# A change to a kernel

A Trainium2 kernel in raw Bass. Each change is traced through the code before it is run; then its result is given, and at the end why.

## The inputs

The reference program's inputs, by name, type and shape:

~~~text
x: float32 [4, 512, 512]
fside_BxS2xS2_0: float32 [4, 512, 512]
ctx_1024: float32 [4, 512, 256]
L0_attn_q_weight: float32 [512, 512]
L0_attn_k_weight: float32 [512, 512]
L0_attn_v_weight: float32 [512, 512]
L0_attn_o_weight: float32 [512, 512]
L0_attn_q_bias: float32 [512]
L0_attn_k_bias: float32 [512]
L0_attn_v_bias: float32 [512]
L0_attn_o_bias: float32 [512]
L0_ffn_router_w: float32 [8, 512]
L0_ffn_w1: float32 [2048, 512]
L0_ffn_b1: float32 [2048]
L0_ffn_w2: float32 [512, 2048]
L0_ffn_b2: float32 [512]
~~~

## The kernel

This version passes the check below. Parts that the changes do not touch are left out, as marked.

~~~python
from contextlib import ExitStack
import concourse.bass as bass
from concourse import mybir
F32, BF16, F16, U32 = mybir.dt.float32, mybir.dt.bfloat16, mybir.dt.float16, mybir.dt.uint32
ALU, ACT, AX = mybir.AluOpType, mybir.ActivationFunctionType, mybir.AxisListType
RMAX = bass.bass_isa.ReduceOp.max
P = 128
B, S, D = 4, 512, 512
T = B * S
NT = T // P
CT = D // P
HEADS, DH = 32, 16
# ... lines 13 to 19 left out
ROUND = 12582912.0
# ... lines 21 to 27 left out
FT = FF // P
FFH = D // 2
EPS = 1e-6
Q8 = 127.0
RING = 4
# ... lines 33 to 39 left out
class Own:
    def __init__(self, eng, sem):
        self.eng, self.sem, self.n = eng, sem, 0
    def __call__(self, ins):
        self.n += 1
        ins.then_inc(self.sem, 1)
        self.eng.wait_ge(self.sem, self.n)
def decoder_kernel(nc, x, fside, ctxw, wq, wk, wv, wo, wt, brows, router, w1, b1, w2, b2, out):
    ctx = ExitStack()
    with ctx:
        def sb(name, shape, dt=F32):
            return ctx.enter_context(nc.sbuf_tensor(name, shape, dt))
        def sem(name):
            return ctx.enter_context(nc.semaphore(name))
# ... lines 54 to 59 stand in the diff
        QTF = slab[2][:, 0:4096].bitcast(BF16)
        XF = [slab[3][:, 1024 * n:1024 * n + 1024] for n in range(1, 4)]
        SPLIT = slab[3][:, 4096:7168].bitcast(F16).rearrange("p (r s t) -> p r s t", r=3, s=2)
        WT3 = slab[3][:, 0:6144].rearrange("p (m i o) -> p m i o", m=3, i=CT)
        WR = slab[4][:, 0:4096].rearrange("p (r o d) -> p r o d", r=2, o=CT)
        WI = slab[4][:, 4096:6144].bitcast(BF16).rearrange("p (r o d) -> p r o d", r=2, o=CT)
        WTMP = slab[4][:, 6144:8192].rearrange("p (o d) -> p o d", o=CT)
        V = slab[4][:, :].rearrange("p (b g k c) -> p b g k c", b=B, g=NG, k=KB)
        DGI = slab[2][:, 5120:7168].rearrange("p (m d) -> p m d", d=D)
        DGS = slab[2][:, 4096:5120].rearrange("p (m d) -> p m d", d=D)
        SWI = slab[3][:, 6144:7680].rearrange("p (m d) -> p m d", d=D)
        CBP = slab[3][:, 0:768].bitcast(BF16).rearrange("p (m d) -> p m d", d=D)
# ... lines 72 to 77 left out
        CTX = slab[1][:, :].rearrange("p (g q) -> p g q", q=S)
        H2 = slab[1][:, :].rearrange("p (t d) -> p t d", d=D)
        DIN = (D, FFH)
        def tiles(n, lo, width, dt=F32):
            a = slab[n][:, lo:lo + (width * 4 if dt == F32 else width * 2)]
            a = a if dt == F32 else a.bitcast(dt)
            return a.rearrange("p (t d) -> p t d", t=4)
# ... lines 85 to 90 stand in the diff
            return (n // 2) % 2
        def batch(n):
            return 2 * (n % 2) + n // 4
        def width(n):
            return DIN[layer(n)]
        OWN_SLAB = (2, 4)
        LW = [[tiles(3, 4096 * c + 2048 * a, DIN[a]) for a in range(2)] for c in range(2)]
        LA = [tiles(3, 4096 * c + 3072, FFH) for c in range(2)]
        LXQ = [[tiles(m, 0, w, BF16) for w in DIN] for m in OWN_SLAB]
# ... lines 100 to 109 stand in the diff
        WRAW2 = slab[1][:, :].rearrange("p (o f) -> p o f", o=CT)
        def halves(ap, n):
            return ap.bitcast(F16).rearrange("p (s n f) -> p s n f", s=2, n=n)
        W1T, W2T = halves(slab[3][:, :], CT), halves(slab[4][:, :], FT)
        XG = slab[2][:, 0:4096].rearrange("p (t d) -> p t d", d=D)
        XGT = halves(slab[2][:, 4096:8192], CT)
        HID = [halves(slab[n][:, :], FT) for n in range(2)]
        SPREAD = slab[4][:, 0:DH * P]
# ... lines 118 to 124 stand in the diff
        identf, ones = sb("identf", [P, P]), sb("ones", [P, P])
        identb = sb("identb", [P, P], BF16)
        LWM = [HB[:, 0], HB[:, 1]]
        CXS = HB[:, 0:2]
        VST = HB[:, 2:4].rearrange("p r (k h c) -> p r k h c", k=KB, h=GH)
        stats = sb("stats", [P, NT, 6])
        mv = sb("mv", [P, NT, 2])
        ve, rstd, half = sb("ve", [P, NT]), sb("rstd", [P, NT]), sb("half", [P, NT])
        sw, swi, wamax = sb("sw", [P, 4, CT]), sb("swi", [P, 4, CT]), sb("wamax", [P, CT])
        brow = sb("brow", [4, D])
        hot = sb("hot", [P, S], BF16)
        PARTS = 3 * NC // B
        COMB, GROUP = HB[0:8, 0, 0:64].bitcast(BF16), HB[0:4, 0, 128:256]
        small = {n: sb(n, [P, CT * NC]) for n in ("mx", "mn", "cbias", "cmax", "ind", "pw", "inv", "pws", "sc")}
        tm, tmaxb, s0, s0i = sb("tm", [P, NC]), sb("tmaxb", [P, NC]), sb("s0", [P, NC]), sb("s0i", [P, NC])
        s0col = sb("s0col", [P, NT])
        AQ = sb("AQ", [P, 2, CT, NC])
# ... lines 142 to 145 left out
        MT = SWV[0:32, 0:128].bitcast(F16).rearrange("p (a q) -> p a q", a=2)
        rnd = sb("rnd", [P, 4])
        below = rnd[:, 2:4]
        bound, bounds, qk_scale = sb("bound", [P, 4]), sb("bounds", [P, 4]), sb("qk_scale", [P, 4])
        lr, ls, lsi = sb("lr", [P, CT]), sb("ls", [P, CT]), sb("lsi", [P, CT])
        roots = small["mx"][:, 2 * CT:4 * CT].rearrange("p (a i) -> p a i", a=2)
# ... lines 152 to 158 stand in the diff
            for d in shape:
                n *= d
            words = n if dt != BF16 else n // 2
            a = wbf[:, at[0]:at[0] + words]
            at[0] += words
# ... lines 164 to 186 left out
        RWRAW = route(D)
        LGT = route(S)
        assert at[0] <= 4096
        b1col = sb("b1col", [P, FT])
# ... lines 191 to 199 left out
        PS = ctx.enter_context(nc.psum_tensor("PS", [P, 8, 512], F32))
# ... lines 201 to 208 left out
        def bc(ap):
            return ap.unsqueeze(2).broadcast_to([P, ap.shape[1], CHUNK])
# ... lines 211 to 220 left out
        x_in = [sem(f"x_in{b}") for b in range(B)]
        w_in = [sem(f"w_in{m}") for m in range(4)]
        b_in, wt_in, dgi_ready, hot_ready, swi_ready, swi_out = (
            sem(n) for n in ("b_in", "wt_in", "dgi_ready", "hot_ready", "swi_ready", "swi_out"))
        hot_mm, dgo_ready = sem("hot_mm"), sem("dgo_ready")
        dve_own, pool_own = sem("dve_own"), sem("pool_own")
        consts = sem("consts")
        sw_ready, w_scaled, wi_ready, wb_tr, wb_out = (
            sem(n) for n in ("sw_ready", "w_scaled", "wi_ready", "wb_tr", "wb_out"))
        ve_ready, rstd_ready, rows_ready, rows_tr, rows_out = (
            sem(n) for n in ("ve_ready", "rstd_ready", "rows_ready", "rows_tr", "rows_out"))
        tm_ready, tmax_ready, qs_ready, q_dve, q_act, q_step = (
            sem(n) for n in ("tm_ready", "tmax_ready", "qs_ready", "q_dve", "q_act", "q_step"))
        cbt_ready, dg_ready, swrow_ready, cb_ready, cbp_ready, ab_ready = (
            sem(n) for n in ("cbt_ready", "dg_ready", "swrow_ready", "cb_ready", "cbp_ready", "ab_ready"))
        qk_mm, qk_scaled, qk_h, qk_l = (sem(n) for n in ("qk_mm", "qk_scaled", "qk_h", "qk_l"))
        bound_ready, bounds_ready, scale_ready, kp_ready, identh_ready = (
            sem(n) for n in ("bound_ready", "bounds_ready", "scale_ready", "kp_ready", "identh_ready"))
        split_out = [sem(f"split_out{r}") for r in range(3)]
        v_mm, v_scaled = sem("v_mm"), sem("v_scaled")
        qk_in = [sem(f"qk_in{r}") for r in range(RING)]
        s_ready, s_free, ms_ready, mt_ready, mt_copied = (
            sem(n) for n in ("s_ready", "s_free", "ms_ready", "mt_ready", "mt_copied"))
        mrow_in = [sem("mrow_in0"), sem("mrow_in1")]
        st_ready, probs, vst_ready, pv_done, cx_copied = (
            sem(n) for n in ("st_ready", "probs", "vst_ready", "pv_done", "cx_copied"))
        cx_out = [sem("cx_out0"), sem("cx_out1")]
        den_in = [sem("den_in0"), sem("den_in1")]
        rd_ready, rb_mm = sem("rd_ready"), sem("rb_mm")
# ... lines 250 to 259 stand in the diff
            sem(n) for n in ("lgt_ready", "logit_tr", "wt_tr", "wt_out", "rwt_ready", "logit_mm", "lg_ready", "lg_exp"))
        oh_ready, cum_ready, any_ready, rank_ready, dest_ready, meta_out, meta_in = (
            sem(n) for n in ("oh_ready", "cum_ready", "any_ready", "rank_ready", "dest_ready", "meta_out", "meta_in"))
        sid_ready, xg_zero = sem("sid_ready"), sem("xg_zero")
        xg_in = [sem(f"xg_in{t}") for t in range(ST)]
        sq_ready, b1_ready, f_mm, f_sum, f_top, f_scales, wt_lo, x_lo, gelu_done, hid_lo = (
            sem(n) for n in ("sq_ready", "b1_ready", "f_mm", "f_sum", "f_top", "f_scales", "wt_lo", "x_lo", "gelu_done", "hid_lo"))
        f1_mm, gelu_out, f2_mm, y_ready, y_out = (sem(n) for n in ("f1_mm", "gelu_out", "f2_mm", "y_ready", "y_out"))
# ... lines 268 to 279 left out
        SBANKS = (0, 2)
# ... lines 281 to 303 left out
        def _(sp):
            weights = (wq, wk, wv, wo)
            def load_w(m):
                sp.dma_start(WR[:, m % 2], weights[m].rearrange("(o p) d -> p o d", p=P)).then_inc(w_in[m], 16)
            def load_x(b):
                sp.dma_start(X[:, 4 * b:4 * b + 4], x[b].rearrange("(t p) d -> p t d", p=P)).then_inc(x_in[b], 16)
# ... lines 310 to 321 left out
            def load_qk(i, r):
                for a in range(2):
                    for m, dst in enumerate((QP, KP)):
                        src = QKS[m][:, bass.ds(i, 1), DH * a:DH * a + DH].rearrange("s i j h q -> j (s i) (h q)")
                        sp.dma_start(dst[LOW * a:LOW * a + MROW, r].rearrange("p h q -> p (h q)"),
# ... lines 327 to 352 left out
            def send_context(i, r):
                sp.wait_ge(cx_copied, i + 1)
                g = (i - r % 2) // 2 if isinstance(i, int) else (i - r % 2) * S
                for h in range(GH):
                    p0 = 64 * (r % 2) + DH * h
                    dst = CTX[p0:p0 + DH, g] if isinstance(i, int) else slab[1][p0:p0 + DH, bass.ds((i - r % 2) * (S // 2), S)]
                    sp.dma_start(dst, CXS[32 * h:32 * h + DH, r % 2]).then_inc(cx_out[r % 2], 16)
# ... lines 360 to 374 left out
                sp.wait_ge(c, 5 * 16 * (NI // 2))
            sp.dma_start(DENS[ROWS_A:P], DEN[ROWS_A:P]).then_inc(den_in[1], 16)
            sp.wait_ge(pv_done, KB * NI)
            for n in range(LSTEPS):
                if n >= 4:
# ... lines 380 to 385 stand in the diff
            sp.wait_ge(x2_done, 3)
            sp.dma_start(WRAW1, w1.rearrange("(j p) d -> p j d", p=P)).then_inc(w1_in, 16)
            for k, b in enumerate((0, 2, 1, 3)):
                sp.wait_ge(x2_done, k + 1)
                sp.dma_start(out[b].rearrange("(t p) d -> p t d", p=P), X[:, 4 * b:4 * b + 4]).then_inc(x2_out, 16)
# ... lines 391 to 398 left out
        def _(pool):
            own = Own(pool, pool_own)
            own(nc.gpsimd.memset(identf[:, :], 0.0))
            nc.gpsimd.affine_select(out=identf[:, :], in_=identf[:, :], compare_op=ALU.not_equal, fill=1.0, base=0,
                                    pattern=[[-1, P]], channel_multiplier=1).then_inc(consts, 1)
            own(nc.gpsimd.memset(half[:, :], -0.5))
            nc.gpsimd.memset(ones[:, :], 1.0).then_inc(consts, 1)
            own(nc.gpsimd.memset(rnd[:, 0:1], ROUND))
            nc.gpsimd.memset(rnd[:, 1:2], -ROUND).then_inc(consts, 1)
            def diagonal(dst, scale, signal):
                nc.gpsimd.tensor_tensor(dst.rearrange("p (o q) -> p o q", q=P),
                                        identf[:, :].unsqueeze(1).broadcast_to([P, CT, P]),
                                        scale.unsqueeze(2).broadcast_to([P, CT, P]), ALU.mult).then_inc(signal, 1)
# ... lines 412 to 419 left out
            def inv_std(lo, hi, k):
                pool.wait_ge(ve_ready, k)
                r, v, h = (by_chain(a[:, :])[:, :, lo:hi] for a in (rstd, ve, half))
# ... lines 423 to 440 left out
            def body(i, r):
# ... lines 442 to 446 left out
                if isinstance(i, int) and i in (EARLY, EARLY + 1):
                    n = 64 * (i - EARLY)
                    nc.gpsimd.tensor_copy(SPREAD.rearrange("p (r j) -> p r j", j=DH)[:, n:n + 64],
                                          identf[:, n:n + 64].unsqueeze(2).broadcast_to([P, 64, DH])).then_inc(consts, 1)
            steps(pool, body)
            pool.wait_ge(rb_mm, B * CT)
            diagonal(DGO, swi[:, 3], dgo_ready)
            quantise(2)
            inv_std(0, 1, 2)
            own(nc.gpsimd.memset(ls[:, :], 0.5))
            def root(n):
# ... lines 458 to 477 stand in the diff
            own(nc.gpsimd.memset(onesb[:, :], 1.0))
            own(nc.gpsimd.iota(sid, pattern=[[0, ST]], base=T, channel_multiplier=0))
            own(nc.gpsimd.tensor_copy(SMETA[:, :, 0], sid))
            nc.gpsimd.memset(SMETA[:, :, 1:4], 0.0).then_inc(sid_ready, 1)
            own(nc.gpsimd.iota(dest, pattern=[[P, NT]], base=0, channel_multiplier=1))
# ... lines 483 to 507 left out
        def _(dve):
            own = Own(dve, dve_own)
            dve.wait_ge(consts, 1)
            own(nc.vector.tensor_copy(identb[:, :], identf[:, :]))
            def weight(m):
                dve.wait_ge(w_in[m], 16)
                own(nc.vector.tensor_reduce(wamax[:, :], WR[:, m % 2], AX.X, ALU.max, apply_absolute_value=True))
                own(nc.vector.tensor_scalar(sw[:, m], wamax[:, :], 1.0 / QMAX, 1e-9, ALU.mult, ALU.max))
                nc.vector.reciprocal(swi[:, m], sw[:, m]).then_inc(sw_ready, 1)
            def statistics(lo, hi):
                for t in range(lo, hi):
                    ins = nc.vector.bn_stats(stats[:, t], X[:, t])
                own(ins)
            def moments(lo, hi):
                for t in range(NT):
                    if lo <= t // KB % 2 < hi:
                        ins = nc.vector.bn_aggr(mv[:, t], stats[:, t])
                own(ins)
                nc.vector.tensor_scalar(by_chain(ve[:, :])[:, :, lo:hi], by_chain(mv[:, :, 1])[:, :, lo:hi], LN_EPS, None,
                                        ALU.add).then_inc(ve_ready, 1)
            def norm(k):
# ... lines 529 to 531 left out
                for t in range(NT):
                    if t >= 4:
                        dve.wait_ge(rows_tr, NT * (k - 1) + t - 3)
                    nc.vector.tensor_scalar(HB[:, t % 4], X[:, t], mv[:, t, 0:1], rstd[:, t:t + 1],
                                            ALU.subtract, ALU.mult).then_inc(rows_ready, 1)
            def extremes(b):
                lo, hi = b * BCN // B, (b + 1) * BCN // B
                _, v = quantised(lo, hi)
                nc.vector.tensor_reduce(small["mx"][:, lo:hi], v, AX.X, ALU.max)
                own(nc.vector.tensor_reduce(small["mn"][:, lo:hi], v, AX.X, ALU.min))
            def bound_of_scores():
                dve.wait_ge(b_in, 16)
                own(nc.vector.memset(bound[:, :], 0.0))
                own(nc.vector.tensor_reduce(bound[:, 0:2], sw[:, 0:2], AX.X, ALU.max))
                own(nc.vector.tensor_reduce(qk_scale[0:4, 0:1], brow[:, :], AX.X, ALU.max, apply_absolute_value=True))
                nc.vector.tensor_scalar(bound[0:4, 2:4], identf[0:4, 0:2], qk_scale[0:4, 0:1], None,
                                        ALU.mult).then_inc(bound_ready, 1)
            def scales_of_scores():
                dve.wait_ge(bounds_ready, 1)
                own(nc.vector.scalar_tensor_tensor(bounds[:, 0:2], bounds[:, 0:2], QK_BOUND, bounds[:, 2:4], ALU.mult, ALU.add))
                nc.vector.scalar_tensor_tensor(qk_scale[:, 2:3], bounds[:, 0:1], QK_TOP ** -2.0, bounds[:, 1:2], ALU.mult,
                                               ALU.mult).then_inc(scale_ready, 1)
                own(nc.vector.reciprocal(bounds[:, 2:4], bounds[:, 0:2]))
                own(nc.vector.tensor_scalar(qk_scale[:, 0:2], bounds[:, 2:4], QK_TOP, None, ALU.mult))
            def chunk_bias_parts(k, ps, scale, part, first=0):
                y = CBY[:, first:first + part.shape[1]]
                dve.wait_ge(cb_ready, k)
                own(nc.vector.tensor_tensor(y, ps, scale, ALU.mult))
                for g in range(2):
                    own(nc.vector.tensor_copy(part, y))
                    ins = nc.vector.scalar_tensor_tensor(part if g else y, part, below[:, g:g + 1], y, ALU.mult, ALU.add)
# ... lines 563 to 565 left out
            def quantise(k, bias_parts):
                s = small
                flat = {n: s[n][:, :] for n in s}
                own(nc.vector.tensor_tensor(flat["sc"], flat["mx"], flat["mn"], ALU.add))
                own(nc.vector.tensor_scalar(flat["cbias"], flat["sc"], 0.5, None, ALU.mult))
                own(nc.vector.tensor_tensor(flat["mx"], flat["mx"], flat["cbias"], ALU.subtract))
                own(nc.vector.tensor_tensor(flat["mn"], flat["cbias"], flat["mn"], ALU.subtract))
                own(nc.vector.tensor_tensor(flat["cmax"], flat["mx"], flat["mn"], ALU.max))
                nc.vector.tensor_reduce(tm[:, :].rearrange("p (b n) -> p b n", b=B),
                                        s["cmax"][:, :].rearrange("p (b c n) -> p b n c", b=B, c=CT), AX.X,
# ... lines 576 to 580 left out
                def each_tile(ap):
                    return ap[:, :].rearrange("p (b n) -> p b n", b=B).unsqueeze(2).broadcast_to([P, B, CT, NC // B])
# ... lines 583 to 585 left out
                def passes(j, dst):
                    return nc.vector.scalar_tensor_tensor(flat[dst], flat["cmax"], 2.0 ** (7 - j), flat["mx"],
                                                          ALU.mult, ALU.is_gt)
                own(passes(0, "ind"))
                for j in range(7):
# ... lines 591 to 593 left out
                    own(nc.vector.scalar_tensor_tensor(flat["pw"], flat[now], 1.0, flat["pw"], ALU.add, ALU.mult))
# ... lines 595 to 597 left out
                own(nc.vector.reciprocal(flat["inv"], flat["sc"]))
                own(nc.vector.tensor_scalar(s0[:, :], s0[:, :], 1e-9, None, ALU.max))
                own(nc.vector.reciprocal(s0i[:, :], s0[:, :]))
                own(nc.vector.tensor_tensor(flat["mn"].rearrange("p (c b n) -> p c b n", b=B, c=CT), over_channels(s["cbias"]),
                                            s0i[:, :].rearrange("p (b n) -> p b n", b=B).unsqueeze(1).broadcast_to(
                                                [P, CT, B, NC // B]), ALU.mult))
                nc.vector.tensor_copy(CBX[k - 1].rearrange("p c (b g n) -> p (c b) g n", b=B, g=4),
                                      flat["mn"].rearrange("p (c n) -> p c n", n=NC // B).unsqueeze(2).broadcast_to(
                                          [P, CT * B, 4, NC // B]))
                for n, m in enumerate(((0, 1, 2), (3,))[k - 1]):
                    ins = nc.vector.tensor_scalar(pick[n].rearrange("p (b g n) -> p b g n", b=B, g=4),
                                                  s0i[0:4, :].rearrange("p (b n) -> p b n", b=B).unsqueeze(2).broadcast_to(
                                                      [4, B, 4, NC // B]), identf[0:4, m:m + 1], None, ALU.mult)
# ... lines 611 to 614 left out
                for lo, hi in ((0, Q_HALF), (Q_HALF, Q_DVE)):
                    part, v = quantised(lo, hi)
                    own(nc.vector.tensor_tensor(v, v, bc(s["cbias"][:, lo:hi]), ALU.subtract))
                    own(nc.vector.tensor_tensor(v, v, bc(s["inv"][:, lo:hi]), ALU.mult))
                    own(nc.vector.tensor_scalar(part, part, ROUND, ROUND, ALU.add, ALU.subtract))
# ... lines 620 to 627 left out
            own(nc.vector.tensor_copy(COMB.rearrange("p (t j) -> p t j", j=8), identb[0:8, 0:8].unsqueeze(1).broadcast_to([8, 16, 8])))
            own(nc.vector.tensor_copy(GROUP.rearrange("p (b g j) -> p b g j", b=4, g=4),
                                      identf[0:4, 0:4].unsqueeze(1).unsqueeze(3).broadcast_to([4, 4, 4, 8])))
# ... lines 631 to 650 left out
            for m in range(2):
                ins = nc.vector.tensor_tensor(AQ[:, m], s0[:, :].unsqueeze(1).broadcast_to([P, CT, NC]),
                                              sw[:, m].unsqueeze(2).broadcast_to([P, CT, NC]), ALU.mult)
# ... lines 654 to 657 left out
            def rest(u):
                dve.wait_ge(qk_h, u + 1)
                nc.vector.tensor_tensor(SPLIT[:, u % 3, 1], XF[u % 3], SPLIT[:, u % 3, 0], ALU.subtract).then_inc(qk_l, 1)
# ... lines 661 to 676 left out
            nc.vector.tensor_copy(identh, identf[:, :]).then_inc(identh_ready, 1)
            def maxima(i, r):
                for j, ahead, x, n in pairs(i):
                    ring, bank = (r + ahead) % RING, SBANKS[x % 2]
                    dve.wait_ge(s_ready, 8 * j + x + 1)
                    nc.vector.tensor_reduce(NM[:, ring].rearrange("p (a x) -> p a x", a=2)[:, :, x], PS[:, bank:bank + 2, :], AX.X,
                                            ALU.max, negate=True).then_inc(s_free, 1)
                    if x == 7:
# ... lines 685 to 689 left out
                        nc.vector.scalar_tensor_tensor(MS_PARTS[:, 1], nm, 1.0 / ROW_UNIT, MS_PARTS[:, 0], ALU.mult,
                                                       ALU.subtract).then_inc(ms_ready, 1)
# ... lines 692 to 702 left out
            for n in range(B * CT):
                if n == 0:
                    dve.wait_ge(den_in[0], 16)
                    nc.vector.reciprocal(RECIP[0:ROWS_A], DENS[0:ROWS_A]).then_inc(rd_ready, 1)
                if n == 2 * CT:
                    dve.wait_ge(den_in[1], 16)
                    nc.vector.reciprocal(RECIP[ROWS_A:P], DENS[ROWS_A:P]).then_inc(rd_ready, 1)
# ... lines 710 to 714 left out
            def bias_parts():
                dve.wait_ge(swi_out, 4)
                chunk_bias_parts(2, PS[:, 7:8], SWIO.unsqueeze(1), CBPO.unsqueeze(1))
            quantise(2, bias_parts)
            def residual(t):
                dve.wait_ge(o_scaled, t + 1)
                nc.vector.tensor_tensor(X[:, t], X[:, t], HB[:, t % 4], ALU.add).then_inc(x1_done, 1)
# ... lines 722 to 730 left out
            residual(NT - 1)
            dve.wait_ge(x1_done, NT)
            for b in (0, 2):
                statistics(KB * b, KB * b + KB)
            moments(0, 1)
# ... lines 736 to 749 stand in the diff
                if n < 2:
                    b = 2 * n + 1
                    statistics(KB * b, KB * b + KB)
                if n == 0:
                    second_norm(1)
# ... lines 755 to 757 left out
                    second_norm(n + 2)
                if n in (4, 5):
                    finish(n - 2)
                if n == 5:
                    moments(0, 1)
# ... lines 763 to 770 stand in the diff
                own(nc.vector.tensor_scalar(lmax[:, :, 0:ic], lmax[:, :, 0:ic], EPS, None, ALU.max))
                own(nc.vector.reciprocal(lr[:, 0:ic], lmax[:, 1, 0:ic]))
                nc.vector.tensor_tensor(lr[:, 0:ic], lr[:, 0:ic], lmax[:, 0, 0:ic], ALU.mult).then_inc(l_ratio, 1)
# ... lines 774 to 784 stand in the diff
                nc.vector.tensor_tensor(wi, wi, PS[:, 4 * c + 3:4 * c + 4, 0:w].broadcast_to([P, 4, w]),
                                        ALU.mult).then_inc(l_xs, 1)
            def steps_of_rounding(n):
                c, xi, wi = chain(n), xin(n), LW[chain(n)][layer(n)]
                dve.wait_ge(l_xs, n + 1)
                nc.vector.tensor_reduce(lmax[:, 0], xi, AX.X, ALU.max, apply_absolute_value=True)
# ... lines 791 to 801 stand in the diff
                for t in range(4):
                    dve.wait_ge(l_mm, 4 * n + t + 1)
                    nc.vector.scalar_tensor_tensor(LH[c][:, t], PS[:, 4 * c + (2, 3, 0, 1)[t]], lsc[c][:, 0, t:t + 1],
                                                   ROWW[c], ALU.mult, ALU.mult).then_inc(l_h, 1)
            def finish(n):
                c = chain(n)
                if layer(n) == 0:
                    dve.wait_ge(l_silu, 2 * (n // 4) + c + 1)
                    own(nc.vector.tensor_tensor(LA[c], LH[c][:, :, 0:FFH], LH[c][:, :, FFH:D], ALU.mult))
                else:
                    b = batch(n)
                    dve.wait_ge(l_h, 4 * n + 4)
                    nc.vector.tensor_tensor(X[:, 4 * b:4 * b + 4], X[:, 4 * b:4 * b + 4], LH[c], ALU.add
# ... lines 815 to 819 left out
            for n in range(LSTEPS):
# ... lines 821 to 826 left out
            product(LSTEPS - 1)
            finish(LSTEPS - 1)
# ... lines 829 to 831 left out
            nc.vector.tensor_reduce(fsum[:, 1:2], b1col[:, :], AX.X, ALU.max, apply_absolute_value=True).then_inc(b1_ready, 1)
# ... lines 833 to 840 left out
            own(nc.vector.tensor_reduce(mxl, LG, AX.X, ALU.max))
            nc.vector.tensor_tensor(LG, LG, mxl.unsqueeze(2).broadcast_to([P, NT, E]), ALU.subtract).then_inc(lg_ready, 1)
            dve.wait_ge(lg_exp, 1)
            own(nc.vector.tensor_reduce(mxl, PR, AX.X, ALU.add))
            own(nc.vector.reciprocal(wgt, mxl))
            own(nc.vector.tensor_tensor(PR, PR, wgt.unsqueeze(2).broadcast_to([P, NT, E]), ALU.mult))
# ... lines 847 to 854 left out
            own(nc.vector.tensor_tensor(OH, iota8.unsqueeze(1).broadcast_to([P, 2 * NT, E]),
                                        idxf.rearrange("p k t -> p (k t)").unsqueeze(2).broadcast_to([P, 2 * NT, E]),
                                        ALU.is_equal))
            nc.vector.tensor_copy(OHB, OH).then_inc(oh_ready, 1)
            def prefix(total, a, b, count):
                src, step = total, 1
                while step < count:
                    dst = a if src is not a else b
                    own(nc.vector.tensor_copy(dst[:, 0:step], src[:, 0:step]))
                    own(nc.vector.tensor_tensor(dst[:, step:count], src[:, step:count], src[:, 0:count - step], ALU.add))
                    src, step = dst, 2 * step
# ... lines 866 to 869 left out
            own(nc.vector.tensor_tensor(TOT, at_end, TOT, ALU.subtract))
            own(nc.vector.tensor_tensor(CUMB, PS[:, 2, 0:2 * NT * E].rearrange("p (t e) -> p t e", e=E), TOT, ALU.add))
            own(nc.vector.tensor_tensor(CUMA, CUMB, OH, ALU.mult))
            own(nc.vector.tensor_reduce(cnt, CUMA, AX.X, ALU.add))
# ... lines 874 to 878 left out
            own(nc.vector.tensor_tensor(META[:, :, 1], cnt[:, 0:NT], cnt[:, NT:2 * NT], ALU.add))
            own(nc.vector.tensor_copy(META[:, :, 2], mv[:, :, 0]))
            own(nc.vector.tensor_copy(META[:, :, 3], rstd[:, :]))
# ... lines 882 to 884 left out
            own(nc.vector.tensor_tensor(wgt, at_end, wgt, ALU.subtract))
            own(nc.vector.tensor_tensor(mxl, PS[:, 4, 0:NT], wgt, ALU.add))
            own(nc.vector.scalar_tensor_tensor(mxl, mxl, -1.0 - 2 * SLOTS, anyk, ALU.add, ALU.mult))
            nc.vector.tensor_scalar(dest, mxl, float(2 * SLOTS), None, ALU.add).then_inc(dest_ready, 1)
            def low(n):
# ... lines 890 to 893 left out
                nc.vector.scalar_tensor_tensor(part[:, 1], ps, fw[:, n // FT:n // FT + 1], part[:, 0], ALU.mult,
                                               ALU.subtract).then_inc(wt_lo, 1)
# ... lines 896 to 900 left out
            own(nc.vector.reciprocal(fbound[:, 0:1], froot[:, 0:1]))
            own(nc.vector.tensor_scalar(fback1, fbound[:, 0:1], 1.0 / W_TOP, None, ALU.mult))
            own(nc.vector.scalar_tensor_tensor(fbound[:, 1:2], fbound[:, 0:1], X_NORM, ftop[:, 1:2], ALU.mult, ALU.add))
            own(nc.vector.reciprocal(fhid, fbound[:, 1:2]))
# ... lines 905 to 914 left out
            own(nc.vector.reciprocal(fback2, froot[:, 1:2]))
# ... lines 916 to 923 left out
            def low_rows(t):
                dve.wait_ge(rows_out, 2 * NT + t + 1)
                nc.vector.tensor_tensor(XGT[:, 1, :, P * t:P * t + P], PS[:, 6 + t % 2].rearrange("p (c q) -> p c q", c=CT),
                                        XGT[:, 0, :, P * t:P * t + P], ALU.subtract).then_inc(x_lo, 1)
            for t in range(ST):
                dve.wait_ge(xg_in[t], 16)
                dve.wait_ge(rows_tr, 2 * NT + t - 3)
                nc.vector.tensor_scalar(HB[:, t % 4], XG[:, t], SMETA[:, t, 2:3], SMETA[:, t, 3:4],
                                        ALU.subtract, ALU.mult).then_inc(rows_ready, 1)
# ... lines 933 to 935 left out
            for n in range(2 * FT):
                h, j = n // FT, n % FT
                dve.wait_ge(gelu_out, n + 1)
                nc.vector.scalar_tensor_tensor(HID[h][:, 1, j], HB[:, n % 4], fhid, HID[h][:, 0, j], ALU.mult,
                                               ALU.subtract).then_inc(hid_lo, 1)
            for t in range(ST):
                dve.wait_ge(f2_mm, t + 1)
                own(nc.vector.scalar_tensor_tensor(YR[:, t % 2], PS[:, 4 + t % 2], fback2, b2row, ALU.mult, ALU.add))
                nc.vector.scalar_tensor_tensor(XG[:, t], YR[:, t % 2], SMETA[:, t, 1:2], XG[:, t], ALU.mult,
                                               ALU.add).then_inc(y_ready, 1)
        @block.tensor
        def _(pe):
# ... lines 948 to 984 left out
            for m in range(3):
                pe.wait_ge(dgi_ready, m + 1)
                nc.tensor.matmul(PS[:, m, :], ones[:, :], DGI[:, m], start=True, stop=True).then_inc(swi_ready, 1)
            pe.wait_ge(dg_ready, 2)
            for n in range(2):
                nc.tensor.matmul(PS[:, 4 + n, :], ones[:, :], DGS[:, n], start=True, stop=True).then_inc(swrow_ready, 1)
# ... lines 991 to 1006 left out
            for u in range(NT):
# ... lines 1008 to 1013 left out
                for q in range(2):
                    for i in range(CT):
                        nc.tensor.matmul(PS[:, qk_banks(u) + q, :], WB[:, m, i, P * o:P * o + P], QT[:, 2 * half + q, i],
# ... lines 1017 to 1026 left out
                for i in range(CT):
                    nc.tensor.matmul(PS[:, 6 + u % 2, :], QT[:, u // 4, i, P * (u % 4):P * (u % 4) + P], WB[:, 2, i],
# ... lines 1029 to 1036 left out
            def scores(i, r, lo, hi):
                for j, ahead, x, n in pairs(i, lo, hi):
                    ring, bank = (r + ahead) % RING, SBANKS[x % 2]
# ... lines 1040 to 1043 left out
                    for a in range(2):
                        rows = slice(LOW * a, LOW * a + MROW)
                        ins = nc.tensor.matmul(PS[:, bank + a, :], QP[rows, ring, p, P * t:P * t + P], KP[rows, ring, p, :],
# ... lines 1047 to 1121 left out
            nc.tensor.matmul(PS[:, 6, :], ones[:, :], DGO, start=True, stop=True).then_inc(swi_ready, 1)
            chunk_bias(2, 3, (7,))
            pe.wait_ge(q_dve, 3)
            for t in range(NT):
# ... lines 1126 to 1130 left out
                for i in range(CT):
                    nc.tensor.matmul(PS[:, t % 4, :], QT[:, t // 4, i, P * (t % 4):P * (t % 4) + P], WB[:, 3, i], start=i == 0,
# ... lines 1133 to 1139 left out
            def turn_maxima(n):
                c = chain(n)
                if n >= 2:
                    pe.wait_ge(l_h, 4 * (n - 1))
                for a, m, ready in ((1, LWM[c], l_wmax), (0, LXM[c], l_max)):
                    pe.wait_ge(ready, n + 1)
# ... lines 1146 to 1157 stand in the diff
                pe.wait_ge((l_xq, l_wq)[k], n + 1)
                if k:
                    pe.wait_ge(l_out, 3 * n + 1)
                for i in range(width(n) // P):
                    for t in range(4):
                        ins = nc.tensor.transpose(ps[:, S * i + P * t:S * i + P * t + P],
                                                  (LXQ, LWQ)[k][c][layer(n)][:, t, P * i:P * i + P], identb[:, :])
                ins.then_inc(l_qt, 1)
            turn_maxima(0)
# ... lines 1167 to 1174 stand in the diff
                if more:
                    spread_roots(n + 1)
                turn(n, 1)
                pe.wait_ge(l_out, 3 * n + 3)
                for t in range(4):
                    for i in range(ic):
                        ins = nc.tensor.matmul(PS[:, 4 * c + (2, 3, 0, 1)[t]], LXT[c][layer(n)][:, i, P * t:P * t + P],
                                               LWT[c][layer(n)][:, i], start=i == 0, stop=i == ic - 1)
                    ins.then_inc(l_mm, 1)
            pe.wait_ge(l_h, 8 * B)
            norm(2)
            pe.wait_ge(rw_in, 16)
            for i in range(CT):
                ins = nc.tensor.transpose(PS[:, 0, E * i:E * i + E], RWRAW[0:E, P * i:P * i + P], identf[0:E, 0:E])
# ... lines 1189 to 1197 left out
            for q in range(KB):
                ins = nc.tensor.transpose(PS[:, 0, P * q:P * q + P], LGT[:, P * q:P * q + P], identf[:, :])
# ... lines 1200 to 1209 left out
            for k, (lo, hi) in enumerate(((0, 2), (2, 3))):
                pe.wait_ge(sq_ready, k + 1)
                nc.tensor.matmul(PS[:, 3 - k, 256 + lo:256 + hi], ones[:, :], fsum[:, lo:hi], start=True, stop=True).then_inc(f_mm, 1)
            for n in range(2 * FT):
# ... lines 1214 to 1217 left out
                for i in range(CT):
                    raw = WRAW1[:, n, P * i:P * i + P] if n < FT else WRAW2[:, i, P * (n - FT):P * (n - FT) + P]
                    ins = nc.tensor.transpose(PS[:, WBANK[n % 4], P * i:P * i + P], raw, identf[:, :])
# ... lines 1221 to 1248 left out
        def _(act):
            def weight(m):
                act.wait_ge(wb_tr, m + 1)
                nc.scalar.activation(WB[:, m], WTRB, ACT.Copy).then_inc(wb_out, 1)
            def norm(k, dst=HT, count=NT):
                for t in range(count):
                    n = NT * (k - 1) + t
                    act.wait_ge(rows_tr, n + 1)
                    nc.scalar.activation(HT[:, t // 4, :, P * (t % 4):P * (t % 4) + P] if dst is HT
                                         else dst[:, 0, :, P * t:P * t + P], PS[:, 8 - norm_banks(k) + t % norm_banks(k)].rearrange(
                                             "p (c q) -> p c q", c=CT), ACT.Copy).then_inc(rows_out, 1)
            def round_weight(m):
# ... lines 1261 to 1263 left out
                for o in range(CT):
                    nc.scalar.activation(WTMP[:, o], WR[:, m % 2, o], ACT.Identity, bias=rnd[:, 0:1],
                                         scale=swi[:, m, o:o + 1]).then_inc(w_scaled, 1)
# ... lines 1267 to 1269 left out
                nc.scalar.activation(WI[:, m % 2], WTMP[:, :, :], ACT.Identity, bias=rnd[:, 1:2]).then_inc(wi_ready, 1)
            def quantise(k):
# ... lines 1272 to 1274 left out
                for bias, scale in ((small["ind"], None), (None, small["inv"])):
                    for q in range(lo, hi):
                        part, _ = quantised(q, q + 1)
                        nc.scalar.activation(part, part, ACT.Identity, bias=bias[:, q:q + 1] if bias else rnd[:, 0:1],
                                             scale=scale[:, q:q + 1] if scale else 1.0).then_inc(q_step, 1)
                    count_q[0] += hi - lo
                    act.wait_ge(q_step, count_q[0])
                nc.scalar.activation(a, a, ACT.Identity, bias=rnd[:, 1:2]).then_inc(q_step, 1)
                count_q[0] += 1
                act.wait_ge(q_step, count_q[0])
                for q in range(lo, hi):
                    part, _ = quantised(q, q + 1)
                    ins = nc.scalar.activation(QTF[:, CHUNK * q:CHUNK * q + CHUNK], part, ACT.Copy,
                                               scale=small["pws"][:, q:q + 1])
# ... lines 1289 to 1302 left out
            for n, row in enumerate((SWV, SWO)):
                act.wait_ge(swrow_ready, n + 1)
                nc.scalar.activation(row[:, :], PS[:, 4 + n], ACT.Copy).then_inc(swi_out, 1)
# ... lines 1306 to 1321 left out
            def body(i, r):
                for t in range(16):
# ... lines 1324 to 1327 left out
                    nc.scalar.activation(PROB[:, k, 2 * a + p], PS[:, st_bank(t), :], ACT.Exp,
                                         scale=score_scale).then_inc(probs, 1)
# ... lines 1330 to 1332 left out
            copy_context(NI - 1, RING - 1)
            act.wait_ge(swi_ready, 4)
            nc.scalar.activation(SWIO, PS[:, 6, :], ACT.Copy).then_inc(swi_out, 1)
            quantise(2)
            def silu(n):
# ... lines 1338 to 1346 stand in the diff
                act.wait_ge(l_scaled, 4 * n + 4)
                nc.scalar.activation(LWQ[c][a], LW[c][a], ACT.Identity, bias=rnd[:, 1:2]).then_inc(l_wq, 1)
                if n and layer(n - 1) == 0:
                    silu(n - 1)
                act.wait_ge(l_rowt, n + 1)
                nc.scalar.activation(ROWW[c], PS[:, 4 * c], ACT.Copy).then_inc(l_out, 1)
                for k, dst in enumerate((LXT, LWT)):
                    ps = PS[:, 4 * c + 2 * (1 - k):4 * c + 2 * (1 - k) + 2].rearrange("p a b -> p (a b)").bitcast(BF16)
                    act.wait_ge(l_qt, 2 * n + k + 1)
                    nc.scalar.activation(dst[c][a], ps[:, 0:4 * width(n)].rearrange("p (i t) -> p i t", t=S),
                                         ACT.Copy).then_inc(l_out, 1)
            norm(2)
            act.wait_ge(l_h, 8 * B)
# ... lines 1360 to 1367 left out
            for n in range(2 * FT):
# ... lines 1369 to 1372 left out
                if n < FT:
                    dst, ps = W1T[:, 0, :, P * n:P * n + P], ps.rearrange("p (c q) -> p c q", c=CT)
                else:
                    dst = W2T[:, 0, n - FT]
                nc.scalar.activation(dst, ps, ACT.Copy, scale=fw[:, n // FT:n // FT + 1]).then_inc(wt_out, 1)
# ... lines 1378 to 1380 left out
            for n in range(2 * FT):
# ... lines 1382 to 1385 left out
                nc.scalar.activation(HB[:, n % 4], PS[:, n % 4], ACT.Gelu, bias=b1col[:, j:j + 1],
                                     scale=fback1).then_inc(gelu_done, 1)
                act.wait_ge(gelu_done, n + 1)
                nc.scalar.activation(HID[h][:, 0, j], HB[:, n % 4], ACT.Copy, scale=fhid).then_inc(gelu_out, 1)
# ... lines 1390 to 1415 left out
~~~

## The check

Each version is built for the chip and then run in the instruction-level simulator with its race detector on. The run must end, and the outputs must be finite and agree with the reference within bounds. A version can fail by a data race, a semaphore race, a deadlock, NaN or inf, wrong values, a read of memory that it has not written, or a refusal by the build. The simulator fills memory that was never written with NaN and refuses most reads of bytes that still belong to an earlier tile.

## Change 1, to the kernel above

~~~diff
--- before.py
+++ after.py
@@ -54,6 +54,7 @@
         def dram(name, shape, dt=F32):
             return nc.dram_tensor(name, shape, dt, kind="Internal").ap()
         slab = [sb(f"slab{i}", [P, 8192]) for i in range(5)]
+        WB = sb("WB", [P, 4, CT, D], BF16)
         X = slab[0][:, :].rearrange("p (t d) -> p t d", d=D)
         HT = slab[1][:, :].rearrange("p (b c t) -> p b c t", b=B, c=CT)
         QT = slab[2][:, 0:4096].bitcast(BF16).rearrange("p (b c t) -> p b c t", b=B, c=CT)
@@ -85,6 +86,7 @@
         def turned(n, lo, w):
             return slab[n][:, lo:lo + w * 2].bitcast(BF16).rearrange("p (i t) -> p i t", i=w // P)
         LSTEPS = 2 * B
+        wbf = WB[:, :, :, :].rearrange("p a b c -> p (a b c)").bitcast(F32)
         def chain(n):
             return n % 2
         def layer(n):
@@ -100,10 +102,12 @@
         LWQ = [[tiles(m, 1024, w, BF16) for w in DIN] for m in OWN_SLAB]
         LXT = [[turned(m, 2048, w) for w in DIN] for m in OWN_SLAB]
         LWT = [[turned(m, 3072, w) for w in DIN] for m in OWN_SLAB]
-        LXM = [slab[m][:, 2048:2560] for m in OWN_SLAB]
+        LXM = [slab[m][:, 6144:6656] for m in OWN_SLAB]
         LH = [tiles(m, 4096, D) for m in OWN_SLAB]
-        DIAG = [slab[m][:, 6144:7680].rearrange("p (a d) -> p a d", a=3) for m in OWN_SLAB]
         ROWW = [slab[m][:, 7680:8192] for m in OWN_SLAB]
+        ABSW, ABSX = (wide.rearrange("p (t d) -> p t d", t=4) for wide in (wbf[:, 0:2048], wbf[:, 2048:4096]))
+        def absolute(where, n):
+            return where[:, :, 0:width(n)]
         def xin(n):
             return H2[:, 4 * batch(n):4 * batch(n) + 4] if layer(n) == 0 else LA[chain(n)]
         WRAW1 = slab[2][:, :].rearrange("p (j d) -> p j d", d=D)
@@ -118,7 +122,6 @@
         DENS, RECIP = slab[4][:, 2048:2560], slab[4][:, 2560:3072]
         EARLY = NI - RING
         ROWS_A = (B - 1) * NG * GH
-        WB = sb("WB", [P, 4, CT, D], BF16)
         WOT = sb("WOT", [P, CT, D])
         HB = sb("HB", [P, 4, D])
         SWV, SWO = sb("SWV", [P, D]), sb("SWO", [P, D])
@@ -152,7 +155,6 @@
         lmax = small["mx"][:, 0:2 * CT].rearrange("p (a i) -> p a i", a=2)
         lsc = [small["sc"][:, 2 * CT * c:2 * CT * (c + 1)].rearrange("p (a i) -> p a i", a=2) for c in range(2)]
         lin = [small["inv"][:, 2 * CT * c:2 * CT * (c + 1)].rearrange("p (a i) -> p a i", a=2) for c in range(2)]
-        wbf = WB[:, :, :, :].rearrange("p a b c -> p (a b c)").bitcast(F32)
         at = [0]
         def route(*shape, dt=F32):
             n = 1
@@ -250,10 +252,10 @@
         norm_done = sem("norm_done")
         o_mm, o_scaled, x1_done = (sem(n) for n in ("o_mm", "o_scaled", "x1_done"))
         lw_in = [sem(f"lw_in{n}") for n in range(4)]
-        l_max, l_maxt, l_ratio, l_root, l_diag, l_row, l_xs, l_scale, l_scaled, l_xq, l_wq, l_qt, l_rowt, l_out = (
-            sem("l_" + n) for n in ("max", "maxt", "ratio", "root", "diag", "row", "xs", "scale", "scaled", "xq", "wq", "qt",
+        l_xabs, l_wabs, l_h2, l_max, l_maxt, l_ratio, l_root, l_roots, l_row, l_xs, l_scale, l_xscaled, l_scaled, l_xq, l_wq, l_qt, l_rowt, l_out = (
+            sem("l_" + n) for n in ("xabs", "wabs", "h2", "max", "maxt", "ratio", "root", "roots", "row", "xs", "scale", "xscaled", "scaled", "xq", "wq", "qt",
                                     "rowt", "out"))
-        l_wmax, l_mm, l_h, l_silu, l_diagw = sem("l_wmax"), sem("l_mm"), sem("l_h"), sem("l_silu"), sem("l_diagw")
+        l_wmax, l_mm, l_h, l_silu = sem("l_wmax"), sem("l_mm"), sem("l_h"), sem("l_silu")
         x2_done, x2_out, w1_in, w2_in, b12_in, rw_in, meta_init = (
             sem(n) for n in ("x2_done", "x2_out", "w1_in", "w2_in", "b12_in", "rw_in", "meta_init"))
         lgt_ready, logit_tr, wt_tr, wt_out, rwt_ready, logit_mm, lg_ready, lg_exp = (
@@ -380,6 +382,7 @@
                     sp.wait_ge(l_wq, n - 3)
                 src = (fside, ctxw)[layer(n)][batch(n)]
                 sp.dma_start(LW[chain(n)][layer(n)], src.rearrange("(o p) d -> p o d", p=P)).then_inc(lw_in[n % 4], 16)
+            sp.wait_ge(l_wmax, LSTEPS)
             sp.dma_start(RWRAW[0:E], router).then_inc(rw_in, 16)
             sp.dma_start(b1col[:, :], b1.rearrange("(j p) -> p j", p=P), allow_slow_non_contiguous=True).then_inc(b12_in, 16)
             sp.dma_start(b2row, b2.unsqueeze(0).broadcast_to([P, D])).then_inc(b12_in, 16)
@@ -458,20 +461,15 @@
                 w = width(n) // P
                 pool.wait_ge(l_ratio, n + 1)
                 nc.gpsimd.tensor_tensor(lsi[:, 0:w], lr[:, 0:w], ls[:, 0:w], ALU.pow).then_inc(l_root, 1)
-            def weight_diagonal(n):
-                c = chain(n)
-                pool.wait_ge(l_scale, n + 1)
-                nc.gpsimd.tensor_tensor(DIAG[c][:, 2].rearrange("p (o q) -> p o q", q=P),
-                                        identf[:, :].unsqueeze(1).broadcast_to([P, CT, P]),
-                                        lsc[c][:, 1].unsqueeze(2).broadcast_to([P, CT, P]), ALU.mult).then_inc(l_diagw, 1)
             for n in range(LSTEPS):
                 root(n)
                 if n == 1:
                     inv_std(1, 2, 3)
                 if n == 5:
                     inv_std(0, 1, 4)
-                weight_diagonal(n)
             inv_std(1, 2, 5)
+            pool.wait_ge(l_max, LSTEPS)
+            pool.wait_ge(l_wmax, LSTEPS)
             own(nc.gpsimd.memset(tri[:, :], 1.0))
             own(nc.gpsimd.affine_select(out=tri[:, :], in_=tri[:, :], compare_op=ALU.is_ge, fill=0.0, base=0,
                                         pattern=[[1, P]], channel_multiplier=-1))
@@ -736,14 +734,14 @@
             def second_norm(n):
                 dve.wait_ge(rstd_ready, 2 + n // 4)
                 for t in range(4 * batch(n), 4 * batch(n) + 4):
-                    ins = nc.vector.tensor_scalar(H2[:, t], X[:, t], mv[:, t, 0:1], rstd[:, t:t + 1], ALU.subtract,
-                                                  ALU.mult)
-                own(ins)
+                    nc.vector.tensor_scalar(H2[:, t], X[:, t], mv[:, t, 0:1], rstd[:, t:t + 1], ALU.subtract,
+                                            ALU.mult).then_inc(l_h2, 1)
+            def largest_of_tiles(dst, a, signal):
+                own(nc.vector.tensor_tensor(a[:, 0:2], a[:, 0:2], a[:, 2:4], ALU.max))
+                nc.vector.tensor_tensor(dst, a[:, 0], a[:, 1], ALU.max).then_inc(signal, 1)
             def weight_maxima(n):
-                dve.wait_ge(lw_in[n % 4], 16 * (n // 4 + 1))
-                nc.vector.tensor_reduce(LWM[chain(n)][:, 0:width(n)],
-                                        LW[chain(n)][layer(n)].rearrange("p t d -> p d t"), AX.X, ALU.max,
-                                        apply_absolute_value=True).then_inc(l_wmax, 1)
+                dve.wait_ge(l_wabs, n + 1)
+                largest_of_tiles(LWM[chain(n)][:, 0:width(n)], absolute(ABSW, n), l_wmax)
             def meanwhile(n):
                 if n + 1 < LSTEPS:
                     weight_maxima(n + 1)
@@ -763,8 +761,12 @@
             def scales(n):
                 c, w, xi, wi = chain(n), width(n), xin(n), LW[chain(n)][layer(n)]
                 ic = w // P
-                nc.vector.tensor_reduce(LXM[c][:, 0:w], xi.rearrange("p t d -> p d t"), AX.X, ALU.max,
-                                        apply_absolute_value=True).then_inc(l_max, 1)
+                if layer(n) == 0:
+                    dve.wait_ge(l_xabs, 2 * (n // 4) + c + 1)
+                    largest_of_tiles(LXM[c][:, 0:w], absolute(ABSX, n), l_max)
+                else:
+                    nc.vector.tensor_reduce(LXM[c][:, 0:w], xi.rearrange("p t d -> p d t"), AX.X, ALU.max,
+                                            apply_absolute_value=True).then_inc(l_max, 1)
                 dve.wait_ge(l_maxt, n + 1)
                 own(nc.vector.tensor_reduce(lmax[:, :, 0:ic], PS[:, 4 * c:4 * c + 2, 0:w].rearrange(
                     "p a (i q) -> p a i q", q=P), AX.X, ALU.max))
@@ -774,11 +776,7 @@
                 dve.wait_ge(l_ratio, n + 1)
                 dve.wait_ge(l_root, n + 1)
                 own(nc.vector.tensor_scalar(roots[:, 1, 0:ic], lsi[:, 0:ic], EPS, None, ALU.max))
-                own(nc.vector.reciprocal(roots[:, 0, 0:ic], roots[:, 1, 0:ic]))
-                nc.vector.tensor_tensor(DIAG[c][:, 0:2, 0:w].rearrange("p a (i q) -> p a i q", q=P),
-                                        identf[:, :].unsqueeze(1).unsqueeze(1).broadcast_to([P, 2, ic, P]),
-                                        roots[:, :, 0:ic].unsqueeze(3).broadcast_to([P, 2, ic, P]),
-                                        ALU.mult).then_inc(l_diag, 1)
+                nc.vector.reciprocal(roots[:, 0, 0:ic], roots[:, 1, 0:ic]).then_inc(l_roots, 1)
                 meanwhile(n)
                 dve.wait_ge(l_row, 2 * n + 2)
                 nc.vector.tensor_tensor(xi, xi, PS[:, 4 * c + 2:4 * c + 3, 0:w].broadcast_to([P, 4, w]), ALU.mult)
@@ -791,11 +789,6 @@
                 own(nc.vector.tensor_reduce(lmax[:, 1], wi, AX.X, ALU.max, apply_absolute_value=True))
                 own(nc.vector.tensor_scalar(lsc[c], lmax, EPS, 1.0 / Q8, ALU.max, ALU.mult))
                 nc.vector.reciprocal(lin[c], lsc[c]).then_inc(l_scale, 1)
-                dve.wait_ge(l_scale, n + 1)
-                for t in range(4):
-                    ins = nc.vector.tensor_scalar(xi[:, t], xi[:, t], lin[c][:, 0, t:t + 1], ROUND, ALU.mult, ALU.add)
-                own(ins)
-                nc.vector.tensor_scalar(LXQ[c][layer(n)], xi, ROUND, None, ALU.subtract).then_inc(l_xq, 1)
             def product(n):
                 c = chain(n)
                 dve.wait_ge(l_out, 3 * n + 3)
@@ -1146,12 +1139,15 @@
                     for i in range(width(n) // P):
                         ins = nc.tensor.transpose(PS[:, 4 * c + a, P * i:P * i + P], m[:, P * i:P * i + P], identf[:, :])
                 ins.then_inc(l_maxt, 1)
+            def in_every_row(bank, column):
+                return nc.tensor.matmul(bank, column.broadcast_to([P, P]), identf[:, :], start=True, stop=True)
             def spread_roots(n):
-                c, w = chain(n), width(n)
-                pe.wait_ge(l_diag, n + 1)
+                c = chain(n)
+                pe.wait_ge(l_roots, n + 1)
                 for a in range(2):
-                    nc.tensor.matmul(PS[:, 4 * c + 2 + a, 0:w], ones[:, :], DIAG[c][:, a, 0:w], start=True,
-                                     stop=True).then_inc(l_row, 1)
+                    for i in range(width(n) // P):
+                        ins = in_every_row(PS[:, 4 * c + 2 + a, P * i:P * i + P], roots[:, a, i:i + 1])
+                    ins.then_inc(l_row, 1)
             def turn(n, k):
                 c = chain(n)
                 ps = PS[:, 4 * c + 2 * (1 - k):4 * c + 2 * (1 - k) + 2].rearrange("p a b -> p (a b)").bitcast(BF16)
@@ -1167,8 +1163,10 @@
             spread_roots(0)
             for n in range(LSTEPS):
                 c, ic, more = chain(n), width(n) // P, n + 1 < LSTEPS
-                pe.wait_ge(l_diagw, n + 1)
-                nc.tensor.matmul(PS[:, 4 * c, :], ones[:, :], DIAG[c][:, 2], start=True, stop=True).then_inc(l_rowt, 1)
+                pe.wait_ge(l_scale, n + 1)
+                for t in range(4):
+                    ins = in_every_row(PS[:, 4 * c, P * t:P * t + P], lsc[c][:, 1, t:t + 1])
+                ins.then_inc(l_rowt, 1)
                 if more:
                     turn_maxima(n + 1)
                 turn(n, 0)
@@ -1338,9 +1336,31 @@
                 act.wait_ge(l_h, 4 * n + 4)
                 gate = LH[chain(n)][:, :, 0:FFH]
                 nc.scalar.activation(gate, gate, ACT.Silu).then_inc(l_silu, 1)
+            def magnitude_of_w(n):
+                act.wait_ge(lw_in[n % 4], 16 * (n // 4 + 1))
+                if n:
+                    act.wait_ge(l_wmax, n)
+                nc.scalar.activation(absolute(ABSW, n), LW[chain(n)][layer(n)], ACT.Abs).then_inc(l_wabs, 1)
+            def magnitude_of_x(n):
+                before = 2 * (n // 4) + chain(n)
+                act.wait_ge(l_h2, 4 * before + 4)
+                if n:
+                    act.wait_ge(l_max, 4 * (n // 4) + chain(n) if chain(n) else n - 2)
+                nc.scalar.activation(absolute(ABSX, n), xin(n), ACT.Abs).then_inc(l_xabs, 1)
+            magnitude_of_w(0)
+            magnitude_of_x(0)
             for n in range(LSTEPS):
-                c, a = chain(n), layer(n)
+                if n + 1 < LSTEPS:
+                    magnitude_of_w(n + 1)
+                    if layer(n + 1) == 0:
+                        magnitude_of_x(n + 1)
+                c, a, xi = chain(n), layer(n), xin(n)
                 act.wait_ge(l_scale, n + 1)
+                for t in range(4):
+                    nc.scalar.activation(xi[:, t], xi[:, t], ACT.Identity, bias=rnd[:, 0:1],
+                                         scale=lin[c][:, 0, t:t + 1]).then_inc(l_xscaled, 1)
+                act.wait_ge(l_xscaled, 4 * n + 4)
+                nc.scalar.activation(LXQ[c][a], xi, ACT.Identity, bias=rnd[:, 1:2]).then_inc(l_xq, 1)
                 for t in range(4):
                     nc.scalar.activation(LW[c][a][:, t], LW[c][a][:, t], ACT.Identity, bias=rnd[:, 0:1],
                                          scale=lin[c][:, 1, t:t + 1]).then_inc(l_scaled, 1)
~~~

### Trace

1. The hunks in order.
 - `WB` is allocated earlier. `wbf` is defined earlier over the same bytes.
 - `LXM` moves to slab columns 6144:6656. `DIAG` goes. `ABSW` and `ABSX` take `wbf` 0:2048 and 2048:4096.
 - New semaphores `l_xabs`, `l_wabs`, `l_h2`, `l_roots`, `l_xscaled`. `l_diag` and `l_diagw` go.
 - SP waits `l_wmax` 8 before the `RWRAW` load.
 - Pool drops `weight_diagonal` and waits `l_max` 8 and `l_wmax` 8 before `tri`.
 - DVE: `second_norm` signals `l_h2` per tile, `weight_maxima` and layer-0 `scales` fold tiles of magnitudes, the diagonal product goes, the x rounding goes.
 - PE: rows come from `in_every_row` with `roots` and `lsc`.
 - ACT: writes the magnitudes and rounds x into `LXQ`.

2. Space and overlaps. `WB` is only reordered, so the total is unchanged. It holds 8192 bf16, which is 4096 fp32, so `ABSW` covers `WB[:, 0:2]` and `ABSX` covers `WB[:, 2:4]`. In slabs 2 and 4, `LXT` is 2048:3072, `LWT` 3072:4096, `LH` 4096:6144, `LXM` 6144:6656 and `ROWW` 7680:8192. Nothing overlaps.

3. Does ACT overwrite `WB` while PE still reads it? `magnitude_of_w(0)` writes only `WB[:, 0:2]`, whose last readers are the q/k matmuls, finished before attention. The output projection reads `WB[:, 3]`, inside `ABSX`. `magnitude_of_x(0)` waits `l_h2` 4, and DVE signals that after `dve.wait_ge(x1_done, NT)`, which follows every output product through `o_scaled`. Closed.

4. `in_every_row` values. lhsT[k, m] = col[k] and rhs is the identity, so out[m, j] = col[j]. That equals ones times the diagonal. The Trainium skill gives the matmul as lhsT.T @ rhs. The stationary operand is `[P, 1]` broadcast to `[P, P]`, step 0 in the free dimension, with dim 0 still one partition; both operands are fp32. Several start=True matmuls share a bank at disjoint 128 columns. By the PSUM page start clears bits and not data, and nothing accumulates across pieces. Bank 4c+2 gets `roots[:, 0]`, as before.

5. New PE reads of `roots` and `lsc`. `roots[:, 1]` is written under `own`, and the reciprocal signals `l_roots`. The next DVE write of `roots` is in `scales(n+1)`, after `dve.wait_ge(l_row, 2 * n + 2)`, and the last matmul of each a increments `l_row`. `lsc[c]` is rewritten at step n+2, after `product(n)` waited `l_out` 3n+3. ACT gives that count only after `l_rowt` n+1. Both close.

6. `ABSW` reuse. For n=1 ACT waits `l_wmax` 1, for n=4 `l_wmax` 4, for n=7 `l_wmax` 7: each time the previous fold is complete. DVE waits `l_wabs` n+1. The in-place fold runs under `own` before the second one reads it. Loads use `lw_in[n % 4]` at 16 or 32. DVE scales `wi` only after `weight_maxima(n)`, so the raw weights are read first.

7. `ABSX` reuse. The layer-0 steps are 0, 1, 4 and 5.
 - `l_h2` waits are 4, 8, 12 and 16. The tiles come in the order `second_norm` 0, 1, 4, 5.
 - `l_max` waits: n=1 needs 1, n=4 needs 2, n=5 needs 5. Each is the count after the previous `ABSX` reader.
 - DVE waits for `l_xabs` are 1, 2, 3 and 4.
 The removed `own(ins)` in `second_norm` raises a question about DVE reading H2 in `tensor_tensor(xi, xi, ...)`. DVE waits `l_xabs` first, and ACT had waited `l_h2`, so the order holds through ACT.

8. Deadlock at the start. ACT emits w(0) and x(0). DVE folds w(0), raising `l_wmax` to 1, and `scales(0)` raises `l_max` to 1. ACT trip 0 then emits w(1). PE turns maxima 0, Pool gives root 0, and DVE signals `l_roots` 1. `meanwhile(0)` needs `l_wabs` 2, which is available. It then calls `second_norm(1)`, raising `l_h2` to 8, and x(1) can run. ACT goes on to `l_scale` 1. No cycle.

9. Deadlock in the middle. `meanwhile(n)` needs ACT trip n to begin, hence trip n-1 to end. That needs `turn(n-1, 1)` on PE, which follows `spread_roots(n)`. `l_roots` n+1 is signalled before `meanwhile(n)`, so PE moves. At ACT trip 3, x(4) needs `l_h2` 12. The guard of `second_norm(n + 2)` is left out; its argument 4 gives trip 2, where no later ACT work is required. At trip 4, x(5) needs `l_max` 5, the first signal of `scales(4)`, whose own need `l_xabs` 3 came from trip 3. `silu(n-1)` runs in trips 1, 2, 5 and 6 and waits `l_h` 4n, which rests on `l_out` of the earlier trip. The last trip adds no magnitude.

10. x rounding on ACT. ACT starts after `l_scale` n+1, when DVE's scaling and maxima are complete. Four in-place scalings signal `l_xscaled`, and the wait 4n+4 precedes `LXQ`. The biases are ±ROUND, as for weights. `LXQ[c]` from step n-2 was read by PE before `l_qt`, for which ACT waited in trip n-2. `LA[c]` is rewritten only in `finish(4)` or `finish(5)`, long after `product` of step 2 or 3. Integers up to 127 fit bf16.

11. Router buffers in `wbf`. SP waits `l_wmax` 8, reached in `meanwhile(6)`, after the last `ABSX` read at `l_max` 6. Pool waits both counts at 8. DVE's route writes follow its own loop and ACT's follow `l_h` 64.

12. Pool without `weight_diagonal`: `root(n+1)` waits `l_ratio` n+2, after DVE read `lsi` under `own`. `WRAW1` over slab 2 waits `x2_done` 3, after step 6. `WRAW2`'s wait, over H2, is left out; H2 is last used in step 5. `Abs` is a filler function of every ScalarE table set, per the Trainium skill.

13. The riskiest new access is ACT's `ABSX` write into bytes the output projection reads as `WB[:, 3]`. `l_h2` behind `x1_done` NT closes it. The next risks are the zero-step stationary operand and the left-out lines. No printed line leads to a fault, so a pass is forecast.

Verdict before the run: it passes the check (chance of passing: 82 in 100).

### Result

The version passed the check. It also gave the right result on a Trainium2 chip.

## Why change 1 passed

A near version failed with a data race:

~~~text
RaceCondition: Single-core race (core 0)
WRITE(WB) without proper synchronization with prior op READ(WB) which is PE instruction #2508, but this WRITE is only synchronized with PE instructions through #2487.
Prior Instruction I-4683 :  PE Matmult out=[dt.float32@PS_set+1536:[[4096, 128], [1, 512]]] in=[dt.bfloat16@WB_set+6144:[[8192, 128], [1, 512]], dt.bfloat16@slab2_set+384:[[16384, 128], [1, 128]]] start_tensor_calc=True stop_tensor_calc=False tile_size=(128, 128) tile_position=(0, 0) 
[cut]
~~~

From that version to this one:

~~~diff
--- before.py
+++ after.py
@@ -106,5 +106,5 @@
         LH = [tiles(m, 4096, D) for m in OWN_SLAB]
         ROWW = [slab[m][:, 7680:8192] for m in OWN_SLAB]
-        ABSX, ABSW = (wide.rearrange("p (t d) -> p t d", t=4) for wide in (wbf[:, 0:2048], wbf[:, 2048:4096]))
+        ABSW, ABSX = (wide.rearrange("p (t d) -> p t d", t=4) for wide in (wbf[:, 0:2048], wbf[:, 2048:4096]))
         def absolute(where, n):
             return where[:, :, 0:width(n)]
~~~

The likeliest place to break was `WB`'s reuse as scratch while PE still runs the output projection. `magnitude_of_w(0)` is the first ACT work after `quantise(2)`; no printed ACT instruction between them waits for the projection. It waits only on `lw_in[0]`, a DMA that nothing printed ties to those matmuls. It is safe because `ABSW` is `wbf[:, 0:2048]`, which is `WB[:, 0:2]`, the q/k weights, last read before attention. `ABSX` covers `WB[:, 2:4]`, including the projection's `WB[:, 3]`. Its first write waits `act.wait_ge(l_h2, 4 * before + 4)`, and DVE raises `l_h2` only after `dve.wait_ge(x1_done, NT)`, hence after every projected tile was added.

The near version swaps the two names, so the unguarded first Abs falls on `WB[:, 2:4]`. Its message names a READ at `WB_set+6144`. With 2048 bf16 per weight, that is `WB[:, 3]` with i=0. `slab2_set+384` and `PS_set+1536` give tile t=3 in bank 3. The WRITE was ordered only through PE #2487, not #2508. The message does not name the writer; likely it is `magnitude_of_w(0)`. The rule comes from the code and the message: a reused range needs a wait chain behind its last reader on another engine.

The trace in hindsight. The forecast was right. Step 3 decided it: it places `ABSW` on q/k weights and closes `ABSX` with `l_h2` behind `x1_done`, the very pair the near version reverses. One number is false: step 11 says ACT's route writes follow `l_h` 64, but `act.wait_ge(l_h, 8 * B)` with B = 4 waits for 32, which is all 4 signals of the 8 steps, so its conclusion stands. Recounted: `l_h2` 4, 8, 12, 16; `l_max` 1, 2, 5; `l_wmax` 8 in `meanwhile(6)`; silu trips 1, 2, 5, 6.

Step 3 leans on the left-out `o_scaled` signal, step 9 on the left-out guard of `second_norm(n + 2)`, and step 12 on the left-out wait for `WRAW2`. The simulator pass and the right chip result settle, for the runs made, the doubt about the zero-step stationary operand in steps 4 and 13.

To carry over. When dead weights become scratch for several temporaries, check for each temporary which slice it covers, the last reader of that slice, and whether its own first write waits behind that reader; two equal-sized halves are not interchangeable.
